# Order of the addends in the mixture-of-experts combine: the expert bias moves behind expert 0, and the coefficient transpose is split from it (Vector and Tensor engines)

A Trainium2 kernel in raw Bass, reviewed for correctness before it was run.

## The reference

~~~python
import numpy as np
import jax
import jax.numpy as jnp
def _softmax(x, axis=-1):
    return jax.nn.softmax(x, axis=axis)
def _gelu(x):
    return jax.nn.gelu(x, approximate=True)
def _silu(x):
    return jax.nn.silu(x)
def _sigmoid(x):
    return jax.nn.sigmoid(x)
def _layernorm(x, axis=-1, eps=1e-05):
    m = jnp.mean(x, axis=axis, keepdims=True)
    v = jnp.var(x, axis=axis, keepdims=True)
    return (x - m) / jnp.sqrt(v + eps)
def _scatter_add(tgt, idx, src, axis=0):
    return tgt.at[idx].add(src)
def _segment_sum(src, seg, n):
    return jax.ops.segment_sum(src, seg, n)
kernel_name = 'mk_gnn_ffn_d1_gnn_r8_93006f'
def setup_inputs(seed: int=0):
    np.random.seed(seed)
    _w = jnp.asarray
    def _rec_inputs():
        import jax
        import jax.numpy as jnp
        _gk = jax.random.key(seed)
        x = -0.0003713 + 1 * jax.random.normal(jax.random.fold_in(_gk, 1), (6250, 256), jnp.float32)
        _s = jax.random.randint(jax.random.fold_in(_gk, 2), (100000,), 0, 6250, jnp.int32)
        _d = jax.random.randint(jax.random.fold_in(_gk, 3), (100000,), 0, 6250, jnp.int32)
        _loop = jnp.arange(6250, dtype=jnp.int32)
        src = jnp.concatenate([_s, _d, _loop])
        dst = jnp.concatenate([_d, _s, _loop])
        _o = jnp.argsort(dst, stable=True)
        src = src[_o]
        dst = dst[_o]
        return (x, src, dst)
    x, src, dst = _rec_inputs()
    def _L0_gnn_setup():
        import jax, jax.numpy as jnp
        import numpy as np
        N = 6250
        E = 100000
        IN = 256
        H = 8
        C = 32
        NEG_SLOPE = 0.2
        LN_EPS = 1e-05
        def _gat_block(x, edge_index, W, att_src, att_dst, bias, ln_scale, ln_bias):
            src, dst = (edge_index[0], edge_index[1])
            h = (x @ W).reshape(N, H, C)
            a_src = jnp.einsum('nhc,hc->nh', h, att_src)
            a_dst = jnp.einsum('nhc,hc->nh', h, att_dst)
            alpha = jax.nn.leaky_relu(a_src[src] + a_dst[dst], NEG_SLOPE)
            amax = jax.ops.segment_max(alpha, dst, num_segments=N)
            amax = jnp.where(jnp.isfinite(amax), amax, 0.0)
            ex = jnp.exp(alpha - amax[dst])
            denom = jax.ops.segment_sum(ex, dst, num_segments=N)
            attn = ex / (denom[dst] + 1e-16)
            msg = h[src] * attn[:, :, None]
            out = jax.ops.segment_sum(msg, dst, num_segments=N)
            out = out.reshape(N, H * C) + bias
            out = out + x
            out = jax.nn.elu(out)
            mu = jnp.mean(out, axis=-1, keepdims=True)
            var = jnp.var(out, axis=-1, keepdims=True)
            return (out - mu) * jax.lax.rsqrt(var + LN_EPS) * ln_scale + ln_bias
        key = jax.random.key(seed)
        ks = jax.random.split(key, 8)
        x = jax.random.normal(ks[0], (N, IN), dtype=jnp.float32)
        edge_index = jax.random.randint(ks[1], (2, E), 0, N, dtype=jnp.int64)
        W = jax.random.normal(ks[2], (IN, H * C), dtype=jnp.float32) / np.sqrt(IN)
        att_src = jax.random.normal(ks[3], (H, C), dtype=jnp.float32) / np.sqrt(C)
        att_dst = jax.random.normal(ks[4], (H, C), dtype=jnp.float32) / np.sqrt(C)
        bias = jnp.zeros((H * C,), dtype=jnp.float32)
        ln_scale = jnp.ones((H * C,), dtype=jnp.float32)
        ln_bias = jnp.zeros((H * C,), dtype=jnp.float32)
        return {'x': x, 'edge_index': edge_index, 'W': W, 'att_src': att_src, 'att_dst': att_dst, 'bias': bias, 'ln_scale': ln_scale, 'ln_bias': ln_bias}
    _L0_gnn_all = _L0_gnn_setup()
    _L0_gnn_in = {k: v for k, v in _L0_gnn_all.items() if k in ('W', 'att_src', 'att_dst', 'bias', 'ln_scale', 'ln_bias')}
    del _L0_gnn_all
    def _L0_ffn_setup():
        import jax, jax.numpy as jnp
        import numpy as np
        E, D, H, TOP_K = (6, 256, 256, 2)
        ROUTER_H = D // 2
        key = jax.random.key(seed)
        ks = jax.random.split(key, 12)
        s = 1.0 / np.sqrt(D)
        sh = 1.0 / np.sqrt(H)
        sr = 1.0 / np.sqrt(ROUTER_H)
        return {'features': jax.random.normal(ks[0], (8, 512, D), dtype=jnp.float32), 'router_w1': jax.random.uniform(ks[1], (D, ROUTER_H), jnp.float32, -s, s), 'router_b1': jnp.zeros((ROUTER_H,), jnp.float32), 'router_w2': jax.random.uniform(ks[2], (ROUTER_H, E), jnp.float32, -sr, sr), 'router_b2': jnp.zeros((E,), jnp.float32), 'expert_w1': jax.random.uniform(ks[3], (E, D, H), jnp.float32, -s, s), 'expert_b1': jnp.zeros((E, H), jnp.float32), 'expert_w2': jax.random.uniform(ks[4], (E, H, H), jnp.float32, -sh, sh), 'expert_b2': jnp.zeros((E, H), jnp.float32), 'expert_w3': jax.random.uniform(ks[5], (E, H, D), jnp.float32, -sh, sh), 'expert_b3': jnp.zeros((E, D), jnp.float32)}
    _L0_ffn_all = _L0_ffn_setup()
    _L0_ffn_in = {k: v for k, v in _L0_ffn_all.items() if k in ('router_w1', 'router_b1', 'router_w2', 'router_b2', 'expert_w1', 'expert_b1', 'expert_w2', 'expert_b2', 'expert_w3', 'expert_b3')}
    del _L0_ffn_all
    return {'x': x, 'src': src, 'dst': dst, 'L0_gnn_W': _L0_gnn_in['W'], 'L0_gnn_att_src': _L0_gnn_in['att_src'], 'L0_gnn_att_dst': _L0_gnn_in['att_dst'], 'L0_gnn_bias': _L0_gnn_in['bias'], 'L0_gnn_ln_scale': _L0_gnn_in['ln_scale'], 'L0_gnn_ln_bias': _L0_gnn_in['ln_bias'], 'L0_ffn_router_w1': _L0_ffn_in['router_w1'], 'L0_ffn_router_b1': _L0_ffn_in['router_b1'], 'L0_ffn_router_w2': _L0_ffn_in['router_w2'], 'L0_ffn_router_b2': _L0_ffn_in['router_b2'], 'L0_ffn_expert_w1': _L0_ffn_in['expert_w1'], 'L0_ffn_expert_b1': _L0_ffn_in['expert_b1'], 'L0_ffn_expert_w2': _L0_ffn_in['expert_w2'], 'L0_ffn_expert_b2': _L0_ffn_in['expert_b2'], 'L0_ffn_expert_w3': _L0_ffn_in['expert_w3'], 'L0_ffn_expert_b3': _L0_ffn_in['expert_b3']}
def reference(x, src, dst, L0_gnn_W, L0_gnn_att_src, L0_gnn_att_dst, L0_gnn_bias, L0_gnn_ln_scale, L0_gnn_ln_bias, L0_ffn_router_w1, L0_ffn_router_b1, L0_ffn_router_w2, L0_ffn_router_b2, L0_ffn_expert_w1, L0_ffn_expert_b1, L0_ffn_expert_w2, L0_ffn_expert_b2, L0_ffn_expert_w3, L0_ffn_expert_b3):
    import jax
    import jax.numpy as jnp
    def _L0_gnn_ref(x, edge_index, W, att_src, att_dst, bias, ln_scale, ln_bias):
        import jax, jax.numpy as jnp
        import numpy as np
        N = 6250
        E = 100000
        IN = 256
        H = 8
        C = 32
        NEG_SLOPE = 0.2
        LN_EPS = 1e-05
        def _gat_block(x, edge_index, W, att_src, att_dst, bias, ln_scale, ln_bias):
            src, dst = (edge_index[0], edge_index[1])
            h = (x @ W).reshape(N, H, C)
            a_src = jnp.einsum('nhc,hc->nh', h, att_src)
            a_dst = jnp.einsum('nhc,hc->nh', h, att_dst)
            alpha = jax.nn.leaky_relu(a_src[src] + a_dst[dst], NEG_SLOPE)
            amax = jax.ops.segment_max(alpha, dst, num_segments=N)
            amax = jnp.where(jnp.isfinite(amax), amax, 0.0)
            ex = jnp.exp(alpha - amax[dst])
            denom = jax.ops.segment_sum(ex, dst, num_segments=N)
            attn = ex / (denom[dst] + 1e-16)
            msg = h[src] * attn[:, :, None]
            out = jax.ops.segment_sum(msg, dst, num_segments=N)
            out = out.reshape(N, H * C) + bias
            out = out + x
            out = jax.nn.elu(out)
            mu = jnp.mean(out, axis=-1, keepdims=True)
            var = jnp.var(out, axis=-1, keepdims=True)
            return (out - mu) * jax.lax.rsqrt(var + LN_EPS) * ln_scale + ln_bias
        return _gat_block(x, edge_index, W, att_src, att_dst, bias, ln_scale, ln_bias)
    def _L0_ffn_ref(features, router_w1, router_b1, router_w2, router_b2, expert_w1, expert_b1, expert_w2, expert_b2, expert_w3, expert_b3):
        import jax, jax.numpy as jnp
        import numpy as np
        E, D, H, TOP_K = (6, 256, 256, 2)
        ROUTER_H = D // 2
        rh = jax.nn.relu(features @ router_w1 + router_b1)
        expert_logits = jax.nn.softmax(rh @ router_w2 + router_b2, axis=-1)
        top_w, top_i = jax.lax.top_k(expert_logits, TOP_K)
        routing_weights = jax.nn.softmax(top_w, axis=-1)
        h1 = jax.nn.relu(jnp.einsum('bsd,edh->bseh', features, expert_w1) + expert_b1)
        h2 = jax.nn.relu(jnp.einsum('bseh,ehf->bsef', h1, expert_w2) + expert_b2)
        expert_out = jnp.einsum('bsef,efo->bseo', h2, expert_w3) + expert_b3
        sel = jnp.take_along_axis(expert_out, top_i[:, :, :, None], axis=2)
        combined = jnp.sum(sel * routing_weights[..., None], axis=2)
        return combined
    edge_index = jnp.stack([src, dst])
    x = x + _L0_gnn_ref(_layernorm(x, axis=-1), edge_index, L0_gnn_W, L0_gnn_att_src, L0_gnn_att_dst, L0_gnn_bias, L0_gnn_ln_scale, L0_gnn_ln_bias)
    x = x + _L0_ffn_ref(_layernorm(x, axis=-1)[None], L0_ffn_router_w1, L0_ffn_router_b1, L0_ffn_router_w2, L0_ffn_router_b2, L0_ffn_expert_w1, L0_ffn_expert_b1, L0_ffn_expert_w2, L0_ffn_expert_b2, L0_ffn_expert_w3, L0_ffn_expert_b3)[0]
    return x
_drawn_inputs = setup_inputs
def setup_inputs(seed=0):
    import zlib
    import numpy as np
    out = dict(_drawn_inputs(seed))
    spreads = {'L0_gnn_bias': (0.0, 0.1),
     'L0_gnn_ln_scale': (1.0, 0.2),
     'L0_gnn_ln_bias': (0.0, 0.1),
     'L0_ffn_router_b1': (0.0, 0.426),
     'L0_ffn_router_b2': (0.0, 0.269),
     'L0_ffn_expert_b1': (0.0, 0.8),
     'L0_ffn_expert_b2': (0.0, 0.566),
     'L0_ffn_expert_b3': (0.0, 0.1)}
    factors = {}
    for name, (base, spread) in spreads.items():
        noise = np.random.default_rng([zlib.crc32(name.encode()), seed]).standard_normal(out[name].shape)
        drawn = base * np.exp(spread * noise) if base else spread * noise
        out[name] = jnp.asarray(drawn.astype(out[name].dtype))
    for name, factor in factors.items():
        out[name] = (out[name] * factor).astype(out[name].dtype)
    return out
~~~

## The kernel before

This version passed the check below.

Parts that the change does not touch are left out, as marked.

~~~python
from contextlib import ExitStack
import concourse.bass as bass
from concourse import mybir
ALU = mybir.AluOpType
ACT = mybir.ActivationFunctionType
AX = mybir.AxisListType
F32 = mybir.dt.float32
BF16 = mybir.dt.bfloat16
I32 = mybir.dt.int32
U32 = mybir.dt.uint32
P = 128
N = 6250
NE = 206250
D = 256
H = 8
C = D // H
HC = C + 1
ROW = H * HC
NW = -(-N // P)
NPAD = NW * P
EPP = -(-NE // P)
IT = 4
IE = IT * P
GI = 4
GT = GI * IT
HG = GT // 2
NG_MIN = -(-(NE // IE + NW) // GI)
TRIPS = -(-(NG_MIN - 3) // 3)
NG = 3 * TRIPS + 3
NI = NG * GI
LE = NI * IE
NX = 6
RH = 128
BIG = 1e30
SLOPE = 0.2
EPS = 1e-5
TG = 7
NTG = NW // TG
TOK = TG * P
HT = TOK // 2
class Links:
    def __init__(self, engine, sem):
        self.engine, self.sem, self.n, self.trip, self.per_trip = engine, sem, 0, None, 0
    def mark(self, ins):
        ins.then_inc(self.sem, 1)
        self.n += 1
        return self.n if self.trip is None else self.trip * self.per_trip + self.n
    def need(self, mark):
        self.engine.wait_ge(self.sem, mark)
# ... lines 50 to 58 left out
def at_least(engine, sem, value):
    if not (isinstance(value, int) and value <= 0):
        engine.wait_ge(sem, value)
def turn(trip, k):
    return 3 * trip + k, trip + k // 3, k % 3
def build(nc, io):
    with ExitStack() as ctx:
        def sb(name, shape, dt=F32):
            return ctx.enter_context(nc.sbuf_tensor(name, shape, dt))
        def ps(name, shape):
            return ctx.enter_context(nc.psum_tensor(name, shape, F32))
        def sem(name):
            return ctx.enter_context(nc.semaphore(name))
        x_d, src_d, dst_d = io["x"], io["src"], io["dst"]
        out_d = io["out"]
        rows_d = nc.dram_tensor("rows_d", (NPAD, ROW), F32).ap()
        adst_d = nc.dram_tensor("adst_d", (NPAD, H), F32).ap()
        xn_d = nc.dram_tensor("xn_d", (NPAD, D), F32).ap()
        sums_d = nc.dram_tensor("sums_d", (NI * P, ROW), F32).ap()
        arena = sb("arena", [P, 3 * GT * ROW])
        X = arena[:, 0:NW * D].rearrange("p (t d) -> p t d", t=NW)
        G = arena[:, :].rearrange("p (b t c) -> p b t c", b=3, t=GT)
        slot = lambda i, k: GI * k + i
        S = sb("S", [P, 3, GT, P])
        S16 = sb("S16", [P, 3, GT, P], BF16)
# ... lines 84 to 141 left out
        F = sb("F", [GI * H, IE])
# ... lines 143 to 150 left out
        M = sb("M", [P, GI + 1, H])
# ... lines 152 to 154 left out
        R = sb("R", [P, 3, GI + 1, 2 * H])
# ... lines 156 to 178 left out
        st_ps = [b[:, :].bitcast(BF16) for b in (b5, b6)]
        sum_bank = lambda i: (b3, b4)[i % 2][:, 0:ROW]
        s_const = sem("s_const")
        s_ld = sem("s_ld")
# ... lines 183 to 236 left out
        def carve(space, at, *shape):
            n = 1
            for q in shape:
                n *= q
            names = " ".join("abcd"[:len(shape)])
            sizes = {"abcd"[i]: q for i, q in enumerate(shape[:-1])}
            return space[:, at:at + n].rearrange(f"p ({names}) -> p {names}", **sizes), at + n
        XT, at = carve(arena, 0, 2, 2, TOK)
        X1, at = carve(arena, at, 2, TG, D)
        XL, at = carve(arena, at, 2, TG, D)
        SM, at = carve(arena, at, TG, ROW)
        S_flat = S[:, :, :, :].rearrange("p b t e -> p (b t e)")
        h1T, at = carve(S_flat, 0, 2, TOK)
        h2T, at = carve(S_flat, at, 2, TOK)
        rhT = S_flat[:, at:at + TOK]
        EW1 = sb("EW1", [P, NX, 2, D])
        EW2 = sb("EW2", [P, NX, 2, D])
        EW3 = sb("EW3", [P, NX, 2, D])
        RW1 = sb("RW1", [P, 2, RH])
        RW2 = sb("RW2", [P, NX])
        EB3 = sb("EB3", [NX, D])
        RB1 = sb("RB1", [P, 1])
        EB = sb("EB", [P, 2, NX, 2])
        RB2 = sb("RB2", [P, NX])
        VEC = sb("VEC", [P, 3, D])
        den = sb("den", [P, TG * H])
        rden = sb("rden", [P, TG * H])
        st_s = sb("st_s", [P, TG, 6])
        st_m = sb("st_m", [P, TG, 2])
        st_d = sb("st_d", [P, TG])
        st_r = sb("st_r", [P, TG])
        lgs = sb("lgs", [P, TG, NX])
        lmx = sb("lmx", [P, TG])
        lsum = sb("lsum", [P, TG])
        lrec = sb("lrec", [P, TG])
        prob = sb("prob", [P, TG, 8])
        top = sb("top", [P, TG, 8])
        topi = sb("topi", [P, TG, 8], U32)
        topf = sb("topf", [P, TG, 2])
        tdif = sb("tdif", [P, TG])
        tex = sb("tex", [P, TG])
        ten = sb("ten", [P, TG])
        tw = sb("tw", [P, 2, TG])
        expert = sb("expert", [P, TG, NX])
        c1 = sb("c1", [P, TG, NX])
        c2 = sb("c2", [P, TG, NX])
        coef = sb("coef", [P, TG, NX])
        coefT = sb("coefT", [NX, TOK])
        s_ew = sem("s_ew")
        s_xl = sem("s_xl")
        s_sm = sem("s_sm")
        s_smfree = sem("s_smfree")
        s_neg = sem("s_neg")
        s_exp = sem("s_exp")
        s_var4 = sem("s_var4")
        s_sd4 = sem("s_sd4")
        s_xn4 = sem("s_xn4")
        s_tp4 = sem("s_tp4")
        s_xt4 = sem("s_xt4")
        s_bank = sem("s_bank")
        s_lay = sem("s_lay")
        s_lg = sem("s_lg")
        s_lsub = sem("s_lsub")
        s_lexp = sem("s_lexp")
        s_tdif = sem("s_tdif")
        s_tex = sem("s_tex")
        s_coef = sem("s_coef")
        s_cT = sem("s_cT")
        s_coefT = sem("s_coefT")
        s_eo = sem("s_eo")
        s_comb = sem("s_comb")
        s_out = [sem(f"s_out{b}") for b in range(2)]
        lg_ps = b6[:, 0:TG * NX].rearrange("p (t e) -> p t e", t=TG)
        lay_bank = lambda b, n: (b0, b1, b2, b3)[(NLAY * b + n) % 4][:, 0:HT]
        eo_bank = lambda b, n: (b4, b5)[(NCOMB * b + n) % 2][:, 0:D]
        NLAY = 2 + NX * 8
        NCOMB = TG * (NX + 1)
        def apart(engine):
            engine.sem_inc(s_apart, 1)
        def rows_stored(engine):
            engine.wait_ge(s_hst[0], 48 * (NTG // 2 + 1))
            engine.wait_ge(s_hst[1], 48 * (NTG // 2))
        x_t = x_d.rearrange("(t p) d -> p t d", p=P)
        block = ctx.enter_context(nc.Block())
        @block.sync
        def _(sp):
            dst_pp = dst_d[0:P * EPP].rearrange("(p e) -> p e", p=P)
            with nc.allow_non_contiguous_dma(reason="one number per partition"):
                sp.dma_start(last_i[:, :], dst_pp[:, EPP - 1:EPP]).then_inc(s_last, 16)
            sp.dma_start(W_s[:, :, :], io["W"].rearrange("(c p) n -> p c n", p=P)).then_inc(s_w, 16)
            for n, a in enumerate((io["att_src"], io["att_dst"])):
                sp.dma_start(att[:, n, :], a.rearrange("h c -> (h c)").partition_broadcast(P)).then_inc(s_w, 16)
            for g in range(NTG):
                sp.dma_start(X[:, TG * g:TG * (g + 1), :], x_t[:, TG * g:TG * (g + 1), :]).then_inc(s_x[min(g, 3)], 16)
            for tile, dram in zip((EW1, EW2, EW3), (io["ew1"], io["ew2"], io["ew3"])):
                sp.dma_start(tile[:, :, :, :], dram.rearrange("e (c p) n -> p e c n", p=P)).then_inc(s_ew, 16)
            sp.dma_start(RW1[:, :, :], io["rw1"].rearrange("(c p) n -> p c n", p=P)).then_inc(s_ew, 16)
            sp.dma_start(RW2[:, :], io["rw2"]).then_inc(s_ew, 16)
            sp.dma_start(EB3[:, :], io["eb3"]).then_inc(s_ew, 16)
            with nc.allow_non_contiguous_dma(reason="small biases, one per partition"):
                sp.dma_start(RB1[:, :], io["rb1"].rearrange("(p a) -> p a", a=1)).then_inc(s_ew, 16)
                for n, dram in enumerate((io["eb1"], io["eb2"])):
                    for e in range(NX):
                        sp.dma_start(EB[:, n, e, :], dram[e].rearrange("(c p) -> p c", p=P)).then_inc(s_ew, 16)
            sp.dma_start(RB2[:, :], io["rb2"].partition_broadcast(P)).then_inc(s_ew, 16)
            for n, dram in enumerate((io["bias"], io["ln_scale"], io["ln_bias"])):
                sp.dma_start(VEC[:, n, :], dram.partition_broadcast(P)).then_inc(s_ew, 16)
            def store_rows(g, b):
                sp.wait_ge(s_hrow, TG * (g + 1))
                tiles = lambda dram: dram[bass.ds(g * TOK, TOK), :].rearrange("(t p) c -> p t c", p=P)
                sp.dma_start(tiles(rows_d), hrow[b][:, :, 0:ROW]).then_inc(s_hst[b], 16)
                sp.dma_start(tiles(adst_d), hrow[b][:, :, ROW:ROW + H]).then_inc(s_hst[b], 16)
                sp.dma_start(tiles(xn_d), xn_s[b][:, :, :]).then_inc(s_hst[b], 16)
            for g in range(2):
                store_rows(g, g)
            with sp.Fori(1, NTG // 2) as trip:
                for b in range(2):
                    store_rows(2 * trip + b, b)
            store_rows(NTG - 1, 0)
            sp.wait_ge(s_items, 1)
            def load_edges(j, q, b):
                at_least(sp, s_cast, j - 2)
                for i in range(GI):
                    start = sp.value_load(table[0:1, bass.ds(GI * j + i, 1), 0], min_val=0, max_val=LE - IE)
                    sp.dma_start(erow[IT * i:IT * i + IT, b, 0:P],
                                 src_d[bass.ds(start, IE)].rearrange("(k e) -> k e", k=IT)).then_inc(s_eld[b], 16)
                    d = dst_d[bass.ds(start, IE + 2)]
                    sp.dma_start(erow[IT * i:IT * i + IT, b, P:2 * P + 2],
                                 bass.AP(d.tensor, d.offset, [[P, IT], [1, P + 2]])).then_inc(s_eld[b], 16)
            def load_nodes(j, q, b):
                at_least(sp, s_ex, j - 2)
                for i in range(GI):
                    node = sp.value_load(table[0:1, bass.ds(GI * j + i, 1), 1], min_val=0, max_val=NPAD - P)
                    sp.dma_start(R[:, b, 1 + i, 0:H], adst_d[bass.ds(node, P), :]).then_inc(s_nld[b], 16)
            load_edges(*turn(0, 0))
            load_edges(*turn(0, 1))
            rows_stored(sp)
            load_nodes(*turn(0, 0))
            for k in range(2, 6):
                load_edges(*turn(0, k))
                load_nodes(*turn(0, k - 1))
            with sp.Fori(2, NG // 3) as trip:
# ... lines 379 to 388 left out
            def store_nodes(g, b):
                sp.wait_ge(s_comb, NCOMB * (g + 1))
                sp.dma_start(out_d[bass.ds(g * TOK, TOK), :].rearrange("(t p) d -> p t d", p=P),
                             X1[:, b, :, :]).then_inc(s_out[b], 16)
            load_node_group(0)
            for g in range(2):
                load_node_group(g + 1)
                store_nodes(g, g)
            with sp.Fori(1, (NTG - 1) // 2) as trip:
                for b in range(2):
                    load_node_group(2 * trip + b + 1)
                    store_nodes(2 * trip + b, b)
            sp.wait_ge(s_comb, NCOMB * NTG)
            first, full = (NTG - 1) * TOK, N // P - (NTG - 1) * TG
            sp.dma_start(out_d[first:first + full * P, :].rearrange("(t p) d -> p t d", p=P),
                         X1[:, 0, 0:full, :]).then_inc(s_out[0], 16)
            sp.dma_start(out_d[first + full * P:N, :], X1[0:N % P, 0, full, :]).then_inc(s_out[0], 16)
            sp.wait_ge(s_out[0], 16 * ((NTG + 1) // 2 + 1))
            sp.wait_ge(s_out[1], 16 * (NTG // 2))
        @block.gpsimd
        def _(pool):
            iota = lambda o, pat, m: pool.iota(o, pattern=pat, base=0, channel_multiplier=m,
                                               allow_small_or_imprecise_dtypes=True)
            pool.memset(ident[:, :], 0.0).then_inc(s_ld, 1)
# ... lines 413 to 460 left out
            for b in range(3):
                pool.wait_ge(s_sums[b], 16 * (NG // 3 + (GI - 1 if b == 2 else 0)))
            for g in range(NTG):
                at_least(pool, s_smfree, g)
# ... lines 465 to 469 left out
        def _(dve):
# ... lines 471 to 496 left out
            def node_group(g, b, used, x_loaded):
# ... lines 498 to 500 left out
                for t in range(TG + 1):
# ... lines 502 to 505 left out
                    if t:
# ... lines 507 to 510 left out
                        dve.tensor_copy(xnT[:, odd, :, :], (b0, b3)[odd][:, 0:D].rearrange("p (c e) -> p c e", c=2)
                                        ).then_inc(s_xt, 1)
                    if t < TG and x_loaded:
                        dve.wait_ge(*x_loaded)
                        one = statistics_of(g + 1, t)
# ... lines 516 to 583 left out
            def ends(j, q, b, between):
                part = lambda n: Fe16[:, :, n * H:(n + 1) * H]
                dve.wait_ge(s_FP, j + 1)
                dve.wait_ge(s_prep, j + 1)
# ... lines 588 to 598 left out
                dve.tensor_tensor(part(2), Fr[:, :, :], part(1), ALU.subtract).then_inc(s_Fe, 1)
            def shifts(j, q, b, between=lambda n: None):
                dve.wait_ge(s_mt, j + 1)
                dve.wait_ge(s_nld[b], GI * 16 * (q + 1))
# ... lines 603 to 636 left out
                between(GI + 4)
            def logits(j, q, b, between=lambda n: None):
                dve.wait_ge(s_ex, j + 1)
                a_src = G[:, b, :, :].rearrange("p t (h c) -> p t h c", h=H)[:, :, :, C]
# ... lines 641 to 656 left out
            def rescale(j, q, b, i):
# ... lines 658 to 660 left out
                at_least(dve, s_acc, GI * j + i)
                old = acc[:, (b + 2) % 3, GI - 1, :] if i == 0 else acc[:, b, i - 1, :]
                return v.mark(dve.tensor_tensor(scaled[:, :].rearrange("p (h c) -> p h c", h=H),
                                                old.rearrange("p (h c) -> p h c", h=H),
# ... lines 665 to 682 left out
            one_hot(*turn(0, 0))
            def body(trip, k, back=True, prep=True, ahead=True):
                now, ago, following = turn(trip, k), turn(trip, k - 1), turn(trip, k + 1)
                ends(*now, lambda: prep and prepare(*turn(trip, k + 2)))
                if ahead:
                    one_hot(*following)
                def places(n):
                    if prep and n < 2:
                        (place, place_ends)[n](*turn(trip, k + 2))
                if back:
                    logits(*ago, places)
                    message(*ago, 0)
                else:
                    places(0)
                    places(1)
# ... lines 698 to 701 left out
                def old_sums(n):
                    if n == 2 * GI - 1:
                        if ahead:
                            scan(*following)
                    elif back and n == 2 * GI:
                        add(*ago, GI - 1, marks[GI - 1])
                    elif back and n % 2 == 0:
                        marks[n // 2] = rescale(*ago, n // 2)
                    elif back:
# ... lines 711 to 721 left out
            body(TRIPS, 1, prep=False)
            body(TRIPS, 2, prep=False, ahead=False)
            logits(*turn(TRIPS, 2))
            for i in range(GI):
                message(*turn(TRIPS, 2), i)
            for i in range(GI):
                accumulate(*turn(TRIPS, 2), i)
            flat = lambda o: o.rearrange("p t d -> p (t d)")
            over_tiles = lambda n: VEC[:, n, :].unsqueeze(1).to_broadcast([P, TG, D])
            def attention_out(g, b):
                dve.wait_ge(s_xl, 32 * (g + 1))
# ... lines 733 to 736 left out
                v.link(dve.reciprocal(rden[:, :], den[:, :]))
                at_least(dve, s_out[b], 16 * stored[b])
                dve.tensor_tensor(X1[:, b, :, :].rearrange("p t (h c) -> p (t h) c", h=H), sm[:, :, 0:C],
                                  rden[:, :].unsqueeze(2).to_broadcast([P, TG * H, C]), ALU.mult).then_inc(s_smfree, 1)
                dve.wait_ge(s_smfree, g + 1)
                v.link(dve.tensor_tensor(X1[:, b, :, :], X1[:, b, :, :], XL[:, 1, :, :], ALU.add))
                dve.tensor_scalar(XL[:, 1, :, :], X1[:, b, :, :], 0.0, None, ALU.min).then_inc(s_neg, 1)
            def statistics(b):
                for t in range(TG):
                    one = dve.bn_stats(st_s[:, t, :], X1[:, b, t, :])
                v.link(one)
                apart(dve)
                for t in range(TG):
                    one = dve.bn_aggr(st_m[:, t, :], st_s[:, t, :])
                return one
            def elu(g, b):
                dve.wait_ge(s_exp, g + 1)
                v.link(dve.scalar_tensor_tensor(out=flat(X1[:, b, :, :]), in0=flat(XL[:, 1, :, :]), scalar=-1.0,
                                                in1=flat(X1[:, b, :, :]), op0=ALU.add, op1=ALU.max))
                statistics(b).then_inc(s_var4, 1)
            def normalize(out, g, b, done):
                dve.wait_ge(s_sd4, done)
                v.link(dve.reciprocal(st_r[:, :], st_d[:, :]))
                for t in range(TG):
                    one = dve.tensor_scalar(out[:, t, :], X1[:, b, t, :], st_m[:, t, 0:1], st_r[:, t:t + 1],
                                            ALU.subtract, ALU.mult)
                return one
            def first_norm(g, b):
                v.link(normalize(X1[:, b, :, :], g, b, 2 * g + 1))
                v.link(dve.tensor_tensor(X1[:, b, :, :], X1[:, b, :, :], over_tiles(1), ALU.mult))
                v.link(dve.tensor_tensor(X1[:, b, :, :], X1[:, b, :, :], over_tiles(2), ALU.add))
                v.link(dve.tensor_tensor(X1[:, b, :, :], X1[:, b, :, :], XL[:, 0, :, :], ALU.add))
                statistics(b).then_inc(s_var4, 1)
            def second_norm(g, b):
                normalize(XL[:, 1, :, :], g, b, 2 * g + 2).then_inc(s_xn4, 1)
            def route(g, b):
                wide = lambda o, n: o.unsqueeze(2).to_broadcast([P, TG, n])
                dve.wait_ge(s_lg, g + 1)
                v.link(dve.tensor_tensor(lgs[:, :, :], lg_ps, RB2[:, :].unsqueeze(1).to_broadcast([P, TG, NX]), ALU.add))
                v.link(dve.tensor_reduce(lmx[:, :], lgs[:, :, :], AX.X, ALU.max))
                dve.tensor_tensor(lgs[:, :, :], lgs[:, :, :], wide(lmx[:, :], NX), ALU.subtract).then_inc(s_lsub, 1)
                dve.wait_ge(s_lexp, g + 1)
                v.link(dve.tensor_reduce(lsum[:, :], lgs[:, :, :], AX.X, ALU.add))
                v.link(dve.reciprocal(lrec[:, :], lsum[:, :]))
                v.link(dve.tensor_tensor(prob[:, :, 0:NX], lgs[:, :, :], wide(lrec[:, :], NX), ALU.mult))
                apart(dve)
                for t in range(TG):
                    one = dve.max(top[:, t, :], prob[:, t, :])
                v.link(one)
                apart(dve)
                for t in range(TG):
                    one = dve.max_index(topi[:, t, :], top[:, t, :], prob[:, t, :])
                v.link(one)
                dve.tensor_tensor(tdif[:, :], top[:, :, 1], top[:, :, 0], ALU.subtract).then_inc(s_tdif, 1)
                v.link(dve.tensor_copy(topf[:, :, :], topi[:, :, 0:2]))
                v.link(dve.tensor_tensor(c1[:, :, :], expert[:, :, :], wide(topf[:, :, 0], NX), ALU.is_equal))
                v.link(dve.tensor_tensor(c2[:, :, :], expert[:, :, :], wide(topf[:, :, 1], NX), ALU.is_equal))
                dve.wait_ge(s_tex, g + 1)
                v.link(dve.tensor_scalar(ten[:, :], tex[:, :], 1.0, None, ALU.add))
                v.link(dve.reciprocal(tw[:, 0, :], ten[:, :]))
                v.link(dve.tensor_tensor(tw[:, 1, :], tex[:, :], tw[:, 0, :], ALU.mult))
                v.link(dve.tensor_tensor(c1[:, :, :], c1[:, :, :], wide(tw[:, 0, :], NX), ALU.mult))
                v.link(dve.tensor_tensor(c2[:, :, :], c2[:, :, :], wide(tw[:, 1, :], NX), ALU.mult))
                dve.tensor_tensor(coef[:, :, :], c1[:, :, :], c2[:, :, :], ALU.add).then_inc(s_coef, 1)
            def expert_bias(g, b):
                dve.wait_ge(s_cT, g + 1)
                dve.tensor_copy(coefT[:, 0:4 * P], b6[0:NX, :]).then_inc(s_coefT, 1)
                dve.tensor_copy(coefT[:, 4 * P:TOK], b7[0:NX, 0:(TG - 4) * P]).then_inc(s_coefT, 1)
                for t in range(TG):
                    dve.wait_ge(s_eo, NCOMB * g + t + 1)
                    dve.tensor_tensor(X1[:, b, t, :], X1[:, b, t, :], eo_bank(b, t), ALU.add).then_inc(s_comb, 1)
            def combine(g, b, e):
                for t in range(TG):
                    n = TG * (e + 1) + t
                    dve.wait_ge(s_eo, NCOMB * g + n + 1)
                    dve.wait_ge(s_comb, NCOMB * g + n - TG + 1)
                    dve.scalar_tensor_tensor(out=X1[:, b, t, :], in0=eo_bank(b, n), scalar=coef[:, t, e:e + 1],
                                             in1=X1[:, b, t, :], op0=ALU.mult, op1=ALU.add).then_inc(s_comb, 1)
            def node_body(g, b, ahead=True):
                parts = (attention_out, elu, first_norm, second_norm)
                route(g, b)
                for e in range(-1, NX):
                    if e < 0:
                        expert_bias(g, b)
                    else:
                        combine(g, b, e)
                    if ahead and 0 <= e < len(parts):
                        parts[e](g + 1, 1 - b)
            stored = [0, 0]
            dve.wait_ge(s_ew, 16 * 23)
            for part in (attention_out, elu, first_norm, second_norm):
                part(0, 0)
            for g in range(2):
                stored = [1, 0]
                node_body(g, g)
            with dve.Fori(1, (NTG - 1) // 2) as trip:
                v.enter(trip, 2 * 28)
                for b in range(2):
                    stored = [trip + 1, trip]
                    node_body(2 * trip + b, b)
                v.leave((NTG - 1) // 2 - 1)
            node_body(NTG - 1, 0, ahead=False)
        @block.scalar
        def _(act):
            def node_group(g, b, used):
                act.wait_ge(s_var, g + 1)
                nc.scalar.activation(sd[:, b, :], mv[:, b, :, 1], ACT.Sqrt, bias=eps[:, 0:1]).then_inc(s_sd, 1)
                at_least(act, s_hst[b], 48 * used)
                for t in range(TG):
                    act.wait_ge(s_hp, TG * g + t + 1)
                    nc.scalar.copy(hrow[b][:, t, :], (b1, b2)[(b + t) % 2][:, 0:ROW + H]).then_inc(s_hrow, 1)
            act.wait_ge(s_const, 16)
            for g in range(2):
                node_group(g, g, 0)
            with act.Fori(1, NTG // 2) as trip:
                for b in range(2):
                    node_group(2 * trip + b, b, trip)
            node_group(NTG - 1, 0, NTG // 2)
            def casts(j, q, b):
                act.wait_ge(s_eld[b], 2 * GI * 16 * (q + 1))
                at_least(act, s_idxp, j)
                nc.scalar.copy(erowf[:, :], erow[:, b, :]).then_inc(s_cast, 1)
            def gaps(j, q, b):
                act.wait_ge(s_idxp, j + 1)
                nc.scalar.copy(gap[:, b, :], gap_ps).then_inc(s_gap, 1)
            def st_copies(j, q, b):
                at_least(act, s_ex, j)
                for half in range(2):
                    act.wait_ge(s_stp, 2 * j + half + 1)
                    nc.scalar.copy(ST16[:, HG * half:HG * (half + 1), :].rearrange("p t e -> p (t e)"),
                                   st_ps[half]).then_inc(s_st, 1)
            def one_hot_32(j, q, b):
                act.wait_ge(s_S, j + 1)
                at_least(act, s_pm, GI * (j - 2))
                nc.scalar.copy(S[:, b, :, :], S16[:, b, :, :]).then_inc(s_S32, 1)
            def alphas(j, q, b):
                act.wait_ge(s_da, j + 1)
                nc.scalar.activation(alpha[:, b, :, :], da[:, :, :], ACT.Exp).then_inc(s_alpha, 1)
            def weights(j, q, b):
                act.wait_ge(s_df, j + 1)
                w = G[:, b, :, :].rearrange("p t (h c) -> p (t h) c", h=H)[:, :, C]
                nc.scalar.activation(w, df[:, :, :].rearrange("p t h -> p (t h)"), ACT.Exp).then_inc(s_wt, 1)
            def store_sums(j, q, b):
                act.wait_ge(s_acc, GI * (j + 1))
                act.dma_start(sums_d[bass.ds(GI * P * j, GI * P), :].rearrange("(i p) c -> p i c", p=P),
                              acc[:, b, :, :]).then_inc(s_sums[b], 16)
            for k in range(2):
                casts(*turn(0, k))
                gaps(*turn(0, k))
            rows_stored(act)
            def body(trip, k, back=2, prep=True):
# ... lines 888 to 938 left out
            def hidden(g, b, e, lay):
                out = (h1T, h2T)[lay]
                for m in range(2):
                    for hf in range(2):
                        layer(g, b, 2 + 8 * e + 4 * lay + 2 * m + hf, out[:, m, hf * HT:(hf + 1) * HT],
                              EB[:, lay, e, m:m + 1])
            def node_body(g, b, ahead=True):
                router(g, b)
                for e in range(NX):
                    hidden(g, b, e, 0)
                    if e == 0:
                        softmax_exp(g)
                    if ahead and e == 2:
                        negative_exp(g + 1)
                    if ahead and e in (3, 4):
                        deviation(2 * g + e)
                    if ahead and e == 5:
                        transposed(g + 1, 1 - b)
                    hidden(g, b, e, 1)
# ... lines 958 to 965 left out
            with act.Fori(1, (NTG - 1) // 2) as trip:
                for b in range(2):
                    node_body(2 * trip + b, b)
            node_body(NTG - 1, 0, ahead=False)
        @block.tensor
        def _(pe):
# ... lines 972 to 1072 left out
            a_src_rows(*turn(0, 0))
            def body(trip, k, back=True, prep=True, ahead=True):
                now, ago = turn(trip, k), turn(trip, k - 1)
                maxima_back(*now)
                if back:
                    expand(*ago)
                node_maxima(*now)
                if prep:
                    prepare(*turn(trip, k + 2))
                transpose_one_hot(*now)
                if back:
                    for i in range(GI - 1):
                        sum_item(*ago, i)
                if ahead:
                    a_src_rows(*turn(trip, k + 1))
                if back:
                    sum_item(*ago, GI - 1)
            body(0, 0, back=False)
            for k in (1, 2, 3):
                body(0, k)
            with pe.Fori(1, TRIPS) as trip:
                for k in (1, 2, 3):
                    body(trip, k)
            body(TRIPS, 1, prep=False)
            body(TRIPS, 2, prep=False, ahead=False)
            expand(*turn(TRIPS, 2))
            for i in range(GI):
                sum_item(*turn(TRIPS, 2), i)
            pe.wait_ge(s_ew, 16 * 23)
            pe.wait_ge(s_acc, GI * NG)
            def transposes(g, b):
                pe.wait_ge(s_xn4, g + 1)
                for r in range(4):
                    at_least(pe, s_xt4, 4 * g + r - 1)
                    for n in range(4 * r, min(4 * r + 4, 2 * TG)):
                        c, t = n // TG, n % TG
                        one = pe.transpose((b6, b7)[r % 2][:, (n % 4) * P:(n % 4 + 1) * P],
                                           XL[:, 1, t, c * P:(c + 1) * P], ident[:, :])
                    one.then_inc(s_tp4, 1)
            def layer(g, b, n, weights, x, hf):
                pe.wait_ge(s_bank, NLAY * g + n + 1)
                for c in range(2):
                    one = pe.matmul(lay_bank(b, n), weights(c), x[:, c, hf * HT:(hf + 1) * HT],
                                    start=(c == 0), stop=(c == 1))
                one.then_inc(s_lay, 1)
            def router(g, b):
                pe.wait_ge(s_xt4, 4 * (g + 1))
                for hf in range(2):
                    layer(g, b, hf, lambda c: RW1[:, c, :], XT[:, b, :, :], hf)
            def router_logits(g):
                pe.wait_ge(s_bank, NLAY * g + 2 + 4)
                for t in range(TG):
                    one = pe.matmul(lg_ps[:, t, :], rhT[:, t * P:(t + 1) * P], RW2[:, :], start=True, stop=True)
                one.then_inc(s_lg, 1)
            def hidden(g, b, e, lay):
                w, x = ((EW1, XT[:, b, :, :]), (EW2, h1T))[lay]
                if lay:
                    pe.wait_ge(s_bank, NLAY * g + 2 + 8 * e + 4 + 4)
                for m in range(2):
                    for hf in range(2):
                        layer(g, b, 2 + 8 * e + 4 * lay + 2 * m + hf,
                              lambda c: w[:, e, c, m * P:(m + 1) * P], x, hf)
            def to_add(g, b, n, pairs):
                at_least(pe, s_comb, NCOMB * g + max(n - 1, 0))
                for k, (l, r) in enumerate(pairs):
                    one = pe.matmul(eo_bank(b, n), l, r, start=(k == 0), stop=(k == len(pairs) - 1))
                one.then_inc(s_eo, 1)
            def expert_bias(g, b):
                pe.wait_ge(s_coef, g + 1)
                for t in range(TG):
                    one = pe.transpose((b6, b7)[t // 4][0:NX, (t % 4) * P:(t % 4 + 1) * P], coef[:, t, :], ident[:, :])
                one.then_inc(s_cT, 1)
                pe.wait_ge(s_coefT, 2 * (g + 1))
                for t in range(TG):
                    to_add(g, b, t, [(coefT[:, t * P:(t + 1) * P], EB3[:, :])])
            def expert_out(g, b, e):
                pe.wait_ge(s_bank, NLAY * g + 2 + 8 * (e + 1) + 4)
                for t in range(TG):
                    to_add(g, b, TG * (e + 1) + t,
                           [(h2T[:, c, t * P:(t + 1) * P], EW3[:, e, c, :]) for c in range(2)])
            def node_body(g, b, ahead=True):
                router(g, b)
                hidden(g, b, 0, 0)
                router_logits(g)
                hidden(g, b, 0, 1)
                for e in range(1, NX):
                    hidden(g, b, e, 0)
                    if e == 1:
                        expert_bias(g, b)
                    expert_out(g, b, e - 1)
                    if ahead and e == 5:
                        transposes(g + 1, 1 - b)
                    hidden(g, b, e, 1)
                expert_out(g, b, NX - 1)
            transposes(0, 0)
            for g in range(2):
                node_body(g, g)
            with pe.Fori(1, (NTG - 1) // 2) as trip:
                for b in range(2):
                    node_body(2 * trip + b, b)
            node_body(NTG - 1, 0, ahead=False)
_IN = {'W': 'L0_gnn_W', 'att_src': 'L0_gnn_att_src', 'att_dst': 'L0_gnn_att_dst', 'bias': 'L0_gnn_bias',
       'ln_scale': 'L0_gnn_ln_scale', 'ln_bias': 'L0_gnn_ln_bias', 'rw1': 'L0_ffn_router_w1',
       'rb1': 'L0_ffn_router_b1', 'rw2': 'L0_ffn_router_w2', 'rb2': 'L0_ffn_router_b2',
       'ew1': 'L0_ffn_expert_w1', 'eb1': 'L0_ffn_expert_b1', 'ew2': 'L0_ffn_expert_w2',
       'eb2': 'L0_ffn_expert_b2', 'ew3': 'L0_ffn_expert_w3', 'eb3': 'L0_ffn_expert_b3'}
def kernel(**inputs):
    import numpy as np
    import concourse.bacc as bacc
    from concourse.bass_utils import run_bass_kernel_spmd
    x = np.zeros((NPAD, D), np.float32)
    x[:N] = inputs['x']
    src = np.zeros((LE,), np.int32)
    src[:NE] = inputs['src']
    dst = np.full((LE + 2,), NPAD, np.int32)
    dst[0] = -1
    dst[1:NE + 1] = inputs['dst']
    given = {'x': x, 'src': src, 'dst': dst}
    for name, full in _IN.items():
        given[name] = np.ascontiguousarray(inputs[full])
    nc = bacc.Bacc("TRN2", target_bir_lowering=False, num_devices=1)
    io = {name: nc.dram_tensor(f"in_{name}", a.shape, mybir.dt.from_np(a.dtype), kind="ExternalInput").ap()
          for name, a in given.items()}
    io['out'] = nc.dram_tensor("out_x", (N, D), F32, kind="ExternalOutput").ap()
    build(nc, io)
    r = run_bass_kernel_spmd(nc, [{f"in_{name}": a for name, a in given.items()}], core_ids=[0])
    return r.results[0]["out_x"]
~~~

## The change

Each group of seven node tiles adds 49 terms into X1: seven of gated expert bias and six times seven of expert output. The change puts expert 0's output first and the bias second. The Tensor engine can then start expert 0's last layer while the Vector engine copies the transposed coefficients out of PSUM. The old `expert_bias` is split into a transpose or copy-back step and an adding step on both engines, and `first_addend` gives the new numbering.

~~~diff
--- before.py
+++ after.py
@@ -310,8 +310,9 @@
         lay_bank = lambda b, n: (b0, b1, b2, b3)[(NLAY * b + n) % 4][:, 0:HT]
         eo_bank = lambda b, n: (b4, b5)[(NCOMB * b + n) % 2][:, 0:D]
         NLAY = 2 + NX * 8
         NCOMB = TG * (NX + 1)
+        first_addend = lambda e: TG * (e + (e > 0))
         def apart(engine):
             engine.sem_inc(s_apart, 1)
         def rows_stored(engine):
             engine.wait_ge(s_hst[0], 48 * (NTG // 2 + 1))
@@ -797,31 +798,35 @@
                 v.link(dve.tensor_tensor(tw[:, 1, :], tex[:, :], tw[:, 0, :], ALU.mult))
                 v.link(dve.tensor_tensor(c1[:, :, :], c1[:, :, :], wide(tw[:, 0, :], NX), ALU.mult))
                 v.link(dve.tensor_tensor(c2[:, :, :], c2[:, :, :], wide(tw[:, 1, :], NX), ALU.mult))
                 dve.tensor_tensor(coef[:, :, :], c1[:, :, :], c2[:, :, :], ALU.add).then_inc(s_coef, 1)
-            def expert_bias(g, b):
+            def coefficients_back(g):
                 dve.wait_ge(s_cT, g + 1)
                 dve.tensor_copy(coefT[:, 0:4 * P], b6[0:NX, :]).then_inc(s_coefT, 1)
                 dve.tensor_copy(coefT[:, 4 * P:TOK], b7[0:NX, 0:(TG - 4) * P]).then_inc(s_coefT, 1)
-                for t in range(TG):
-                    dve.wait_ge(s_eo, NCOMB * g + t + 1)
-                    dve.tensor_tensor(X1[:, b, t, :], X1[:, b, t, :], eo_bank(b, t), ALU.add).then_inc(s_comb, 1)
+            def expert_bias(g, b):
+                for t in range(TG):
+                    n = TG + t
+                    dve.wait_ge(s_eo, NCOMB * g + n + 1)
+                    dve.wait_ge(s_comb, NCOMB * g + t + 1)
+                    dve.tensor_tensor(X1[:, b, t, :], X1[:, b, t, :], eo_bank(b, n), ALU.add).then_inc(s_comb, 1)
             def combine(g, b, e):
                 for t in range(TG):
-                    n = TG * (e + 1) + t
+                    n = first_addend(e) + t
                     dve.wait_ge(s_eo, NCOMB * g + n + 1)
-                    dve.wait_ge(s_comb, NCOMB * g + n - TG + 1)
+                    if e:
+                        dve.wait_ge(s_comb, NCOMB * g + n - TG + 1)
                     dve.scalar_tensor_tensor(out=X1[:, b, t, :], in0=eo_bank(b, n), scalar=coef[:, t, e:e + 1],
                                              in1=X1[:, b, t, :], op0=ALU.mult, op1=ALU.add).then_inc(s_comb, 1)
             def node_body(g, b, ahead=True):
                 parts = (attention_out, elu, first_norm, second_norm)
                 route(g, b)
-                for e in range(-1, NX):
-                    if e < 0:
+                coefficients_back(g)
+                for e in range(NX):
+                    combine(g, b, e)
+                    if e == 0:
                         expert_bias(g, b)
-                    else:
-                        combine(g, b, e)
-                    if ahead and 0 <= e < len(parts):
+                    if ahead and e < len(parts):
                         parts[e](g + 1, 1 - b)
             stored = [0, 0]
             dve.wait_ge(s_ew, 16 * 23)
             for part in (attention_out, elu, first_norm, second_norm):
@@ -1136,20 +1141,21 @@
                 at_least(pe, s_comb, NCOMB * g + max(n - 1, 0))
                 for k, (l, r) in enumerate(pairs):
                     one = pe.matmul(eo_bank(b, n), l, r, start=(k == 0), stop=(k == len(pairs) - 1))
                 one.then_inc(s_eo, 1)
-            def expert_bias(g, b):
+            def transpose_coefficients(g):
                 pe.wait_ge(s_coef, g + 1)
                 for t in range(TG):
                     one = pe.transpose((b6, b7)[t // 4][0:NX, (t % 4) * P:(t % 4 + 1) * P], coef[:, t, :], ident[:, :])
                 one.then_inc(s_cT, 1)
+            def expert_bias(g, b):
                 pe.wait_ge(s_coefT, 2 * (g + 1))
                 for t in range(TG):
-                    to_add(g, b, t, [(coefT[:, t * P:(t + 1) * P], EB3[:, :])])
+                    to_add(g, b, TG + t, [(coefT[:, t * P:(t + 1) * P], EB3[:, :])])
             def expert_out(g, b, e):
                 pe.wait_ge(s_bank, NLAY * g + 2 + 8 * (e + 1) + 4)
                 for t in range(TG):
-                    to_add(g, b, TG * (e + 1) + t,
+                    to_add(g, b, first_addend(e) + t,
                            [(h2T[:, c, t * P:(t + 1) * P], EW3[:, e, c, :]) for c in range(2)])
             def node_body(g, b, ahead=True):
                 router(g, b)
                 hidden(g, b, 0, 0)
@@ -1157,10 +1163,12 @@
                 hidden(g, b, 0, 1)
                 for e in range(1, NX):
                     hidden(g, b, e, 0)
                     if e == 1:
+                        transpose_coefficients(g)
+                    expert_out(g, b, e - 1)
+                    if e == 1:
                         expert_bias(g, b)
-                    expert_out(g, b, e - 1)
                     if ahead and e == 5:
                         transposes(g + 1, 1 - b)
                     hidden(g, b, e, 1)
                 expert_out(g, b, NX - 1)
~~~

## The check

The check is the build for the chip, then a run in the instruction-level simulator with its race detector on. The run must end, and the outputs must be finite and agree with the reference within bounds. The ways it can end:

A. it passes
B. a data race: two accesses to the same memory (SBUF, PSUM or DRAM) that nothing orders, a PSUM bank conflict among them
C. a semaphore race: a wait that different increments can meet, or an increment or clear that is not ordered with a wait and can change what the wait sees
D. deadlock or hang: instructions wait on each other for ever, whether the build finds the cycle, the simulator stops, or the run times out
E. NaN or inf turns up in an output or on the way
F. wrong values: finite, but they differ from the reference by more than the check allows
G. a read of memory that was never written or still holds another tile's data, or an access out of bounds
H. the build refuses the kernel: no space, an operand or instruction that the hardware rules do not allow, or a check of the builder such as low-precision accumulation
I. the chip stops the program with an error

## The review, before the run

**Numbering.** TG = 7 and NCOMB = 49. `first_addend = lambda e: TG * (e + (e > 0))` gives 0 for e = 0, then 14, 21, 28, 35 and 42. The bias uses `TG + t`, which is 7 to 13. Together they cover 0 to 48 once each.

The Tensor engine issues `expert_out(0)`, `expert_bias`, then `expert_out(1)` onward. The Vector engine runs `combine(0)`, `expert_bias`, then `combine(1)` onward. Both walk n upward, so the s_eo and s_comb counts keep their meaning. They still grow by 49 per group, as `store_nodes` expects.

**eo_bank (b4, b5).** The bank is `(NCOMB * b + n) % 2`. Since 49 is odd and b is g modulo 2, this is the parity of the running index 49g + n. The previous user of a bank is therefore addend n - 2.

`at_least(pe, s_comb, NCOMB * g + max(n - 1, 0))` asks for addends 0 to n - 2 to be consumed. At n = 7 (first bias) it asks for 49g + 6, and at n = 14 for 49g + 13. For n = 0 or 1 it asks for the whole previous group. While one bank is written, the Vector engine can only be reading the other.

**X1 accumulation.** Each `X1[:, b, t, :]` is a chain of read-modify-writes on one engine, so each step needs a wait.
- Bias t waits `NCOMB * g + t + 1`, which is expert 0's tile t.
- Expert 1 at n = 14 + t waits 49g + 8 + t, which is bias tile t at n = 7 + t.
- Later experts wait for n - 7, the previous expert's same tile.
- `combine(0)` drops its wait under `if e:`. Its predecessor is `first_norm`, whose last write of X1 is `v.link`ed. `second_norm`'s reads come before s_xn4, the Tensor engine's transposes, the router and so s_eo. The old bias step, formerly first, had the same cover.

**coef.** This place deserves the least trust, because `combine(0)` formerly stood behind the bias. `coef` is written with `.then_inc(s_coef, 1)` and read as a pointer scalar on the same engine. The Trainium skill's VectorE page warns that such a read can be stale without a semaphore.

Here `coefficients_back` runs first with `dve.wait_ge(s_cT, g + 1)`. s_cT rises only after the Tensor engine passed `pe.wait_ge(s_coef, g + 1)`. The write therefore completes before the read.

**coefT, b6 and b7.** The copies follow s_cT, and the bias matmuls follow `pe.wait_ge(s_coefT, 2 * (g + 1))`. The next Tensor writes of b6 and b7 are `transposes(g + 1)` at e = 5, after that same wait in program order. While the Vector engine copies, the Tensor engine only writes b4 and b5. The next group's overwrite of coefT follows its own s_cT, long after the bias matmuls, whose s_eo the Vector engine has also awaited.

**h2T.** `expert_out(0)` still waits for s_bank 50g + 14, which by the layer waits means layers 0 to 9 have been drained. It still precedes `hidden(1, 1)`, whose s_lay gates the Scalar engine's rewrite of h2T.

**Deadlock.** The Tensor engine transposes the coefficients before `expert_out(0)`. The Vector engine waits s_cT, raises s_coefT twice, then serves addends 0 to 6. The Tensor engine needs s_comb 49g + 1 at n = 2, which the Vector engine can give without the bias. Beyond the running s_eo and s_comb counts, the bias needs only s_coefT, already raised.

`attention_out(g + 1, 1 - b)` still comes after both combine(0) and the bias, as before. No cycle forms in the prologue, the loop or the tail with `ahead=False`.

**Loop counts.** No `v.link` was added or removed, so `v.enter(trip, 2 * 28)` holds. s_cT rises once and s_coefT twice per group. s_eo and s_comb each have one producing engine, and no wait can be met by another's increment.

**Numerics and shapes.** Only the fp32 addition order changes, after routing is fixed. Every operand keeps its shape and dtype, each addend starts its own PSUM group, and nothing new is read unwritten.

The omitted lines could hold a mid-group s_comb wait, but group totals are unchanged and no shown code suggests one.

Chances: A 94%, B 2%, C 1%, D 1%, E 0.3%, F 1%, G 0.3%, H 0.3%, I 0.1%.

Forecast: A

## The result

The version passed the check.

## Why

The run decides the outcome: the build, the simulator and its race detector accepted the reordered combine. The reasons below come from reading the code.

**One numbering on both engines.** `first_addend = lambda e: TG * (e + (e > 0))` gives 0, 14, 21, 28, 35 and 42, and the bias takes `TG + t`, 7 to 13. The Tensor engine issues expert 0, bias, expert 1 onward, and the Vector engine adds in that order. Addend n is therefore the (49g + n + 1)th increment of both s_eo and s_comb, as every wait assumes.

Without `(e > 0)`, expert 1 would be numbered 7 to 13 although it is issued fifteenth to twenty-first. Its bank parity would be off, and its waits on s_eo and s_comb would sit seven too low, so banks could be read or rewritten early (not run).

**Banks b4 and b5.** The bank follows the parity of 49g + n, so the previous user is addend n - 2. `at_least(pe, s_comb, NCOMB * g + max(n - 1, 0))` asks for addends 0 to n - 2 to have been consumed. The first bias addend, n = 7, asks for 49g + 6, which covers addend 5, the previous user of its bank.

**X1.** Each tile is read and written by successive Vector instructions.
- The new bias step waits `dve.wait_ge(s_comb, NCOMB * g + t + 1)`, which is expert 0 on tile t.
- Expert 1 waits for 49g + 8 + t, which is the bias on tile t.
- Omitting the bias wait would have left this order to the s_eo wait alone: before addend 7 + t the Tensor engine waits for s_comb 49g + 6 + t, which covers expert 0 on tile t (not run).
- Expert 0 needs no s_comb wait. It follows `first_norm`, whose last write of X1 is linked, and the reads before s_xn4, which the Tensor engine awaits before the router.

**coef.** Expert 0 now reads it before the bias step. `coefficients_back` first waits s_cT, and the Tensor engine raises s_cT only after `pe.wait_ge(s_coef, g + 1)`. The wait on s_eo gives the same order again, because `transpose_coefficients(g)` stands before `expert_out(g, b, e - 1)` on the Tensor engine.

**Progress.** In code order the Tensor engine has the transposes, expert 0, then the bias. The Vector engine has the copy back, expert 0, then the bias. The copy needs only the transposes, and expert 0 needs neither s_coefT nor the bias.

Suppose the transposes had stayed inside the bias step, behind expert 0. In Tensor order, addend 2 stands ahead of the transposes. In Vector order, the s_cT wait stands ahead of `combine(g, b, 0)`. The Tensor engine would wait at addend 2 for s_comb 49g + 1, while the Vector engine waited for s_cT: a deadlock (not run).

**coefT, b6 and b7.** The bias matmuls wait `pe.wait_ge(s_coefT, 2 * (g + 1))`. The next `transposes` into b6 and b7 come at e = 5, after that wait in program order. During the copy the Tensor engine writes only b4 and b5.

The evidence does not settle whether the new order is faster, since no timing is shown. Nor does it show how far the result sits from the bound; only the order of fp32 additions changed.

## On a chip

No chip run is shown. The Trainium skill's PSUM page says that two engines on the same bank and quadrant at once raise an error; by the code, the s_comb and s_eo waits keep the engines on different banks of b4 and b5, and the s_cT and s_coefT waits separate them on b6 and b7 while the coefficients are copied back. Whether the Tensor engine's stall on the copy really shrinks on a chip rests on nothing shown.

## The review in hindsight

The forecast was right. The deciding step was to recount the s_comb waits under the new numbering with real values: 49g + 6 at the first bias addend, 49g + 8 + t for expert 1. It then walked both engines' orders for a cycle. Its count of 50g + 14 for h2T also holds: layers 6 to 9 are expert 0's second layer.

It chose the right place to distrust, `coef`, whose reader moved ahead of the bias. It closed that with the chain through s_coef and s_cT. A second cover went unmentioned: the s_eo wait orders the same pair, because the transposes precede `expert_out` on the Tensor engine. That omission did not affect the conclusion.

The deadlock paragraph showed why the chosen order works, but did not say that, with the copy back ahead of `combine(g, b, 0)`, the transposes have to stand ahead of addend 2. Leaving the transposes behind expert 0 under that Vector order would have closed a cycle at addend 2.

## What to carry to other kernels

When steps that share a running count change order, recompute every wait from the new index on both engines, including the bank parity and the guard for the bank's previous user. When a step is split, check that the half another engine waits for comes before the first point where its own engine waits for work that the other engine does behind that wait. When a reader moves earlier, find again the semaphore that covers its operands; the Trainium skill's VectorE page says that program order on one engine is not enough.
